# A change to a kernel

A Trainium2 kernel in raw Bass. Each change is traced through the code before it is run; then its result is given, and at the end why.

## The inputs

From the reference program:

~~~python
kernel_name = 'mk_decoder_preln_d2_seqx_r8_d2a8e2'
~~~

The reference program's inputs, by name, type and shape:

~~~text
x: float32 [16, 128, 128]
ctx_512: float32 [16, 120, 64]
L0_attn_W_in: float32 [128, 512]
L0_attn_W_delta: float32 [256, 256]
L0_attn_b_delta: float32 [256]
L0_attn_W_B: float32 [256, 16]
L0_attn_W_C: float32 [256, 16]
L0_attn_A_log: float32 [256, 16]
L0_attn_D_param: float32 [256]
L0_attn_W_out: float32 [256, 128]
L0_xattn_Wq: float32 [128, 128]
L0_xattn_bq: float32 [128]
L0_xattn_Wk: float32 [64, 128]
L0_xattn_bk: float32 [128]
L0_xattn_Wv: float32 [64, 128]
L0_xattn_bv: float32 [128]
L0_ffn_w_router: float32 [128, 8]
L0_ffn_w1: float32 [8, 128, 256]
L0_ffn_w3: float32 [8, 128, 256]
L0_ffn_w2: float32 [8, 256, 128]
L0_ffn_sw1: float32 [128, 256]
L0_ffn_sw3: float32 [128, 256]
L0_ffn_sw2: float32 [256, 128]
L1_attn_omega: float32 [1, 1, 256]
L1_attn_Win: float32 [512, 128]
L1_attn_Wl: float32 [256, 256]
L1_attn_bl: float32 [256]
L1_attn_Wv: float32 [256, 256]
L1_attn_bv: float32 [256]
L1_attn_Wout: float32 [128, 256]
L1_xattn_Wq: float32 [128, 128]
L1_xattn_bq: float32 [128]
L1_xattn_Wk: float32 [64, 128]
L1_xattn_bk: float32 [128]
L1_xattn_Wv: float32 [64, 128]
L1_xattn_bv: float32 [128]
L1_xattn_Wo: float32 [128, 128]
L1_xattn_bo: float32 [128]
L1_ffn_gate_wi: float32 [128, 512]
L1_ffn_gate_bi: float32 [512]
L1_ffn_gate_wo: float32 [512, 128]
L1_ffn_gate_bo: float32 [128]
L1_ffn_exp_wi: float32 [8, 128, 512]
L1_ffn_exp_bi: float32 [8, 512]
L1_ffn_exp_wo: float32 [8, 512, 128]
L1_ffn_exp_bo: float32 [8, 128]
~~~

## The kernel

This version passes the check below. Parts that the changes do not touch are left out, as marked.

~~~python
import numpy as np
import concourse.bass as bass
from concourse import mybir
from contextlib import ExitStack
F32 = mybir.dt.float32
BF16 = mybir.dt.bfloat16
F32R = mybir.dt.float32r
ALU = mybir.AluOpType
ACT = mybir.ActivationFunctionType
AX = mybir.AxisListType
P = 128
B, T, D = 16, 128, 128
N = B * T
GB = 4
NG = B // GB
GT = GB * T
DI = 256
HI = DI // P
NS = 16
LK, DC = 120, 64
E = 8
# ... lines 22 to 25 left out
NH, DK = 16, 8
HQ = 4
EPS = 1e-5
SELU_L = 1.0507009873554805
# ... lines 30 to 33 left out
def decoder_program(nc, a, out):
    with ExitStack() as ctx:
# ... lines 36 to 40 left out
        X = sb("X", [P, B, D])
        LN = sb("LN", [P, 2, N])
        xn = LN[:, 0, :].rearrange("p (b d) -> p b d", b=B)
        xnT = LN[:, 1, :]
        stats = sb("stats", [P, B, 6])
        mv = sb("mv", [P, B, 2])
        rstd = sb("rstd", [P, B])
        mhalf = sb("mhalf", [P, B])
        ident = sb("ident", [P, P])
        ones = sb("ones", [P, P])
        sel = sb("sel", [3 * 32, 32, P], BF16)
        bc3 = sb("bc3", [3 * 32, N], BF16)
# ... lines 53 to 56 left out
        router = sb("router", [P, 6, B, E])
        cw0 = sb("cw0", [P, B, E + 1])
        cw1 = sb("cw1", [P, B, E])
        small = sb("small", [P, 4, B])
        coef = sb("coef", [P, 4, HI])
# ... lines 62 to 86 left out
        xhl = sb("xhl", [P, 2, N], F32R)
        whl = sb("whl", [P, 2, 2, GT], F32R)
        with nc.sbuf_tensor("G", [P, 6, HI, N], F32) as G:
            pass
        qhl = sb("qhl", [P, HI, N], F32R)
        sb("over_G1_to_G4", [P, 4, HI, N])
        kz = sb("kz", [P, 2, 2, HQ * LK], F32R)
# ... lines 94 to 104 stand in the diff
            "w_done", "dots_in", "vl_done", "r_dot", "r_s", "r_r", "r_acc", "r_g", "r_h", "r_lm", "g1_ready", "d_out", "d_res",
            "hq_mm", "hq_ev", "hq_lo", "hk_mm", "hk_ev", "hk_split", "hv_mm", "hv_ev", "bo_mm", "bo_ev", "bo_add", "kz_ready", "vz_ready",
            "hs_mm", "hs_sub", "hs_exp", "hs_inv", "hs_norm", "ht_mm", "ht_ev", "ho_mm", "ho_ev", "hw_mm", "hw_res",
# ... lines 108 to 117 left out
                self.eng.wait_ge(self.s, self.n)
# ... lines 119 to 124 stand in the diff
        gb = lambda g: slice(g * GB, (g + 1) * GB)
        GBUF = lambda i: G[:, i, :, :]
        uT, zT, dT, duT = (GBUF(i) for i in range(4))
        yT = GBUF(4)
        tmpT = GBUF(5)
# ... lines 130 to 134 left out
        kT = G[:, 0, 1, 0:B * LK].rearrange("p (b k) -> p b k", b=B)
        vS = G[:, 1, 0, :].rearrange("p (b d) -> p b d", b=B)
# ... lines 137 to 160 left out
        def bank(i, n=1):
            return ps[:, i:i + n, :]
# ... lines 163 to 169 stand in the diff
            def load(s, pairs):
                for name, src in pairs:
                    sp.dma_start(w[name][:], src).then_inc(S[s], 16)
            load("w_mamba", (("W_in", tiles(a["W_in"])), ("W_delta", half(a["W_delta"])), ("b_delta", a["b_delta"]),
                             ("W_BC", half(a["W_BC"])), ("A_log", half(a["A_log"])), ("D_param", a["D_param"]),
                             ("W_out", half(a["W_out"])), ("omega", a["omega"])))
            load("w_ctx", (("ctxT", a["ctxT"]), ("Wq0", a["Wq0"]), ("bq0", a["bq0"]), ("Wk0", a["Wk0"]),
                           ("Wv0", a["Wv0"]), ("router0", a["router0"])))
            load("w_lru", (("Win1", tiles(a["Win1"])), ("Wl", half(a["Wl"])), ("bl", a["bl"]),
                           ("Wv", half(a["Wv"])), ("bv", a["bv"]), ("Wout1", half(a["Wout1"]))))
            load("w_att", (("Wq1", a["Wq1"]), ("bq1", a["bq1"]), ("Wk1", a["Wk1"]), ("Wv1", a["Wv1"]),
                           ("Wo1", a["Wo1"]), ("bo1", row(a["bo1"]))))
            load("w_gate", (("gate_wi", tiles(a["gate_wi"])), ("gate_bi", a["gate_bi"]),
                            ("gate_wo", half(a["gate_wo"])), ("gate_bo", row(a["gate_bo"])),
                            ("exp_bi", a["exp_bi"]), ("exp_bo", a["exp_bo"])))
# ... lines 185 to 200 left out
            for e in range(E):
                if e >= 2:
                    sp.wait_ge(S["down1"], NG * (e - 1))
                expert1(e % 2, "w_e1b" if e % 2 else "w_e1a", e)
            for g in range(NG):
                sp.wait_ge(S["res1"], NG * (E - 1) + g + 1)
                sp.dma_start(out.rearrange("b t d -> t b d")[:, gb(g), :], X[:, gb(g), :]).then_inc(S["out_sent"], 16)
            sp.wait_ge(S["out_sent"], 16 * NG)
        @block.gpsimd
# ... lines 210 to 222 stand in the diff
                part = sel[32 * k:32 * k + 32, :, :]
                step(gp.affine_select(out=part, in_=part, compare_op=ALU.not_equal, fill=1.0, base=0,
                                      pattern=[[-1, 32], [0, P]], channel_multiplier=1))
# ... lines 226 to 228 left out
            step(gp.affine_select(out=tri[:], in_=tri[:], compare_op=ALU.is_gt, fill=0.0, base=0,
                                  pattern=[[1, E], [-1, E]], channel_multiplier=0))
            for r in range(P // 32):
                part = hmask[32 * r:32 * r + 32, :]
                step(gp.affine_select(out=part, in_=part, compare_op=ALU.is_ge, fill=0.0, base=0,
# ... lines 234 to 246 stand in the diff
                    i, j = g * NS + n, n % 2
                    pool.wait_ge(S["b_copied"], i + 1)
                    if i >= 2:
                        pool.wait_ge(S["scanned"], i - 1)
                    gp.tensor_tensor(
                        dBu[:, j, :].rearrange("p (h n) -> p h n", h=HI), duT[:, :, gcols(g)],
                        Bsb[:, j:j + 1, :].broadcast_to([P, HI, GT]), ALU.mult).then_inc(S["drive"], 1)
# ... lines 254 to 306 left out
            for b in range(B):
# ... lines 308 to 315 left out
                for q in range(2):
                    hh = slice(8 * q, 8 * q + 8)
# ... lines 318 to 323 stand in the diff
            split(N_GATE, w["gate_wi"][:].rearrange("p m n -> p (m n)"))
            def split_e1(e):
                pool.wait_ge(S["w_e1b" if e % 2 else "w_e1a"], 32 * (e // 2 + 1))
                if e >= 2:
                    pool.wait_ge(S["up1_mm"], M1 * NG * (e - 1))
# ... lines 329 to 352 stand in the diff
                    sc.activation(dst[:, m % HI, gcols(g)], bank(4 + m)[:, 0, :], ACT.Silu).then_inc(S["in_silu"], 1)
            for g in range(NG):
                for m in range(HI):
# ... lines 356 to 364 stand in the diff
                    act.wait_ge(S["drive"], i - 1)
                sc.copy(Bsb[:, i % 2, :], bank(4)[:, 0, :]).then_inc(S["b_copied"], 1)
            b_copy(0)
            for g in range(NG):
                act.wait_ge(S["dl_done"], 2 * g + 1)
                for n in range(NS):
# ... lines 371 to 373 left out
                    if i >= 2:
                        act.wait_ge(S["scanned"], i - 1)
                    for m in range(HI):
                        sc.activation(
# ... lines 378 to 390 stand in the diff
                    sc.activation(pr[:, g * GB + b, :], bank(g)[:, 0, b * LK:(b + 1) * LK], ACT.Exp,
# ... lines 392 to 399 stand in the diff
                    act.wait_ge(S["up_mm"], k + 1)
# ... lines 401 to 409 stand in the diff
                for m in range(4):
                    act.wait_ge(S["xz_mm"], 4 * g + m + 1)
                    sc.copy((xi if m < HI else z1)[:, m % HI, gcols(g)], bank(4 + m)[:, 0, :]).then_inc(S["xz_ev"], 1)
# ... lines 413 to 447 left out
            for b in range(-1, B):
                if b >= 1:
                    head_out_copy(b - 1)
                for q in range(2):
# ... lines 452 to 457 left out
                    if b + 1 < B:
# ... lines 459 to 462 left out
                        sc.activation(e1[:, 8 * q:8 * q + 8, :], p1[:, 8 * q:8 * q + 8, :], ACT.Exp,
                                      scale=float(DK) ** -0.5).then_inc(S["hs_exp"], 1)
            head_out_copy(B - 1)
            xnT_copy(5)
            def selu(i, slot, banks, lin_bias, exp_bias, mm_s, act_s):
                for m in range(M1):
                    act.wait_ge(S[mm_s], M1 * i + m + 1)
                    sc.activation(G[:, 0, slot, m * GT:(m + 1) * GT], banks[:, m, :], ACT.Exp, bias=exp_bias[m])
                    sc.activation(G[:, 1, slot, m * GT:(m + 1) * GT], banks[:, m, :], ACT.Relu, bias=lin_bias[m],
                                  scale=SELU_L).then_inc(S[act_s], 1)
# ... lines 473 to 485 left out
        @block.vector
# ... lines 487 to 508 stand in the diff
                step(v.tensor_tensor(pair[:, 0], vo, vb, ALU.is_equal))
                step(v.tensor_tensor(pair[:, 1], vo, vb, ALU.is_gt))
                tb = tri[:].unsqueeze(1).broadcast_to([P, B, E, E])
                step(v.tensor_tensor(pair[:, 0], pair[:, 0], tb, ALU.mult))
                step(v.tensor_tensor(pair[:, 0], pair[:, 0], pair[:, 1], ALU.add))
                step(v.tensor_reduce(router[:, 2], pair[:, 0], AX.X, ALU.add))
                step(v.tensor_scalar(router[:, 3], router[:, 2], 1.5, None, ALU.is_lt))
                step(v.tensor_tensor(router[:, 4], router[:, 3], val, ALU.mult))
# ... lines 517 to 551 stand in the diff
                    dve.wait_ge(S["decay"], HI * i + HI)
                    dve.wait_ge(S["drive"], i + 1)
                    v.tensor_tensor_scan(hst[:, j, :], bank(2 * j, 2).rearrange("p h n -> p (h n)"), dBu[:, j, :], 0.0,
                                         ALU.mult, ALU.add).then_inc(S["scanned"], 1)
                    dve.wait_ge(S["scanned"], i + 1)
                    dve.wait_ge(S["c_bcast"], i + 1)
                    if i >= 2:
                        dve.wait_ge(S["y_acc"], i - 1)
# ... lines 560 to 576 stand in the diff
                                ALU.max, negate=True).then_inc(S["sc_max"], 1)
# ... lines 578 to 600 stand in the diff
                for b in range(GB):
# ... lines 602 to 605 left out
            for i in range((E + 1) * NG + 1):
                if i < (E + 1) * NG:
                    if i >= 2:
                        dve.wait_ge(S["down0"], i - 1)
                    for m in range(M0):
# ... lines 611 to 626 stand in the diff
                    dve.wait_ge(S["v2_mm"], HI * g + m + 1)
                    v.tensor_scalar(vv[:, m, gcols(g)], bank(2 - 2 * m)[:, 0, :], w["bv"][:, m:m + 1], None, ALU.add)\
                        .then_inc(S["v2_ev"], 1)
                dve.wait_ge(S["v2_ev"], HI * (g + 1))
                v.tensor_tensor(sq[:, :, gcols(g)], vv[:, :, gcols(g)], vv[:, :, gcols(g)], ALU.mult).then_inc(S["sq_done"], 1)
# ... lines 632 to 652 left out
            def to_next(t, k):
                src = lamvl.rearrange("p i h (b t) -> p i h b t", b=B)[:, :, :, :, bass.ds(t + 1, 1)]
# ... lines 655 to 678 left out
            for t in range(T - UR + 1, T):
                advance(t, t % UR, last=t == T - 1)
            dve.wait_ge(S["r_h"], T - 1)
# ... lines 682 to 693 stand in the diff
                                       ALU.add, ALU.subtract).then_inc(S["hq_lo"], 1)
            def head_sums(b, q):
# ... lines 696 to 700 left out
                v.reciprocal(small[:, 3, hh], small[:, 2, hh]).then_inc(S["hs_inv"], 1)
            for b in range(B + 2):
                for q in range(2):
                    if q == 0 and 1 <= b <= B:
                        head_sums(b - 1, 1)
                    if b < B:
# ... lines 707 to 716 left out
                        ins.then_inc(S["hs_sub"], 1)
                    if q and b < B:
                        head_sums(b, 0)
                if b >= 2:
                    c = b - 2
                    dve.wait_ge(S["hw_mm"], c + 1)
# ... lines 723 to 730 stand in the diff
            def selu_sum(i, slot, a_s, h_s):
                dve.wait_ge(S[a_s], M1 * (i + 1))
                step(v.tensor_scalar(G[:, 0, slot, :], G[:, 0, slot, :], 1.0, 1.0, ALU.min, ALU.subtract))
                v.scalar_tensor_tensor(G[:, 2, slot, :], G[:, 0, slot, :], SELU_LA, G[:, 1, slot, :], ALU.mult,
                                       ALU.add).then_inc(S[h_s], 1)
# ... lines 736 to 766 left out
            for i in range(E * NG + 1):
# ... lines 768 to 771 left out
                if i >= 1:
                    if i > NG:
                        dve.wait_ge(S["res1"], i - NG)
                    add_expert(i - 1, cw1, (i - 1) // NG, "down1", "res1")
# ... lines 776 to 787 stand in the diff
                        ins = mm(bank(o)[:, 0, b * width:(b + 1) * width], lhs(k, b), rhs(k), start=k == 0, stop=k == ks - 1)
                return ins
            def up(out, n, m, g):
                for k, (i, j) in enumerate(PARTS):
# ... lines 792 to 808 stand in the diff
                        pe.wait_ge(S["dl_relu"], HI * (g - 2) + m + 1)
                    for k in range(HI):
# ... lines 811 to 821 stand in the diff
                   start=True, stop=True).then_inc(S[s], 1)
            def b_ahead(n, g, i):
                pe.wait_ge(S["b_copied"], i + 2)
                broadcast(4, n, g, "b_bcast")
            def c_row(n, g, i):
                pe.wait_ge(S["hc"], i)
                broadcast(5, n + NS, g, "c_bcast")
            def y_sum(i, j, last=False):
                pe.wait_ge(S["hc"], i + 1)
# ... lines 831 to 837 left out
            for g in range(NG):
# ... lines 839 to 852 left out
                y_sum(i0 + NS - 1, 1, last=True)
            for g in range(NG):
# ... lines 855 to 875 stand in the diff
                ins.then_inc(S["sc_mm"], 1)
            for g in range(NG):
                pe.wait_ge(S["sc_exp"], GB * (g + 1))
                pe.wait_ge(S["v_ev"], g + 1)
# ... lines 880 to 882 left out
            for g in range(NG):
                pe.wait_ge(S["pt_ev"], g + 1)
# ... lines 885 to 891 stand in the diff
                    ins = mm(bank(7)[:, 0, b * E:(b + 1) * E], xnT[:, b * T:(b + 1) * T], w["router0"][:], start=True, stop=True)
            ins.then_inc(S["rt_mm"], 1)
            for i in range((E + 1) * NG + 1):
                e, g = divmod(i, NG)
                if i < (E + 1) * NG:
                    if g == 0:
                        pe.wait_ge(S["w_split"], N_E0 + e + 1)
                    if i == 0:
                        pe.wait_ge(S["ln_lo"], 2 * NG)
# ... lines 901 to 907 left out
                if i >= 1:
                    c = i - 1
                    pe.wait_ge(S["hid0"], M0 * (c + 1))
                    if c >= 2:
                        pe.wait_ge(S["res0"], c - 1)
# ... lines 913 to 923 stand in the diff
                    up(bank(4 + m)[:, 0, :], N_WIN1, m, g).then_inc(S["xz_mm"], 1)
            def lam_or_v(g, wt, banks, done, freed):
                for m in range(HI):
# ... lines 927 to 931 left out
                    ins.then_inc(S[done], 1)
# ... lines 933 to 967 left out
            for g in range(NG):
                pe.wait_ge(S["g1_ready"], g + 1)
                down(g, HI, lambda k, b: nb[:, k, (g * GB + b) * T:(g * GB + b + 1) * T], lambda k: w["Wout1"][:, k, :], g)\
                    .then_inc(S["d_out"], 1)
            pe.wait_ge(S["w_att"], 16 * 6)
            for g in range(NG):
# ... lines 974 to 979 stand in the diff
                ins.then_inc(S["hv_mm"], 1)
            pe.wait_ge(S["hv_ev"], 1)
# ... lines 982 to 988 stand in the diff
            def head_scores(b, q):
# ... lines 990 to 1013 left out
            for b in range(B):
                for q in range(2):
# ... lines 1016 to 1023 left out
                    for h in range(8):
                        ins = nc.tensor.transpose(bank(4 + h // 4)[0:LK, 0, (h % 4) * T:(h % 4 + 1) * T], n1[:, 8 * q + h, :], ident[:])
# ... lines 1026 to 1032 stand in the diff
                for b in range(GB):
                    o = bank(4 + g)[:, 0, b * D:(b + 1) * D]
                    for m in range(M1):
                        mm(o, G[:, 2, g % 2, m * GT + b * T:m * GT + (b + 1) * T], w["gate_wo"][:, m, :], start=m == 0, stop=False)
                    ins = mm(o, ones[0:1, :], w["gate_bo"][:], start=False, stop=True)
# ... lines 1038 to 1049 stand in the diff
            pe.wait_ge(S["gl_cw"], 1)
            for g in range(NG):
# ... lines 1052 to 1081 left out
def kernel(**inputs):
# ... lines 1083 to 1103 left out
    for name, src in (("Win1", "Win"), ("Wl", "Wl"), ("Wv", "Wv"), ("Wout1", "Wout")):
# ... lines 1105 to 1116 left out
    res = nc.dram_tensor("out_0_dram", (B, T, D), F32, kind="ExternalOutput").ap()
# ... lines 1118 to 1120 left out
~~~

## The check

Each version is built for the chip and then run in the instruction-level simulator with its race detector on. The run must end, and the outputs must be finite and agree with the reference within bounds. A version can fail by a data race, a semaphore race, a deadlock, NaN or inf, wrong values, a read of memory that it has not written, or a refusal by the build. The simulator fills memory that was never written with NaN and refuses most reads of bytes that still belong to an earlier tile.

## Change 1, to the kernel above

~~~diff
--- before.py
+++ after.py
@@ -94,11 +94,11 @@
         ew1 = R[:, 0, :, :].rearrange("p s (w n) -> p s w n", w=2)
         S = {}
         for name in (
-            "x_in", "w_mamba", "w_ctx", "w_lru", "w_att", "w_gate", "w_e0a", "w_e0b", "w_e1a", "w_e1b", "out_sent",
-            "const", "const_step", "dve_step", "act_step", "pool_step",
+            "x_in0", "x_in1", "x_in2", "x_in3", "w_mamba", "w_ctx", "w_lru", "w_att", "w_gate", "w_e0a", "w_e0b", "w_e1a", "w_e1b", "out_sent",
+            "const", "const_rest", "dve_step", "act_step", "pool_step",
             "ln_stats", "ln_rstd", "ln_xn", "ln_tr", "ln_xnT", "ln_lo", "w_split",
-            "in_mm", "in_silu", "dl_mm", "dl_abs", "dl_relu", "dl_ln", "dl_done", "bc_mm", "bc_split",
-            "diag_ready", "b_bcast", "c_bcast", "decay", "b_copied", "drive", "scanned", "hc", "y_acc", "y_gated", "a_out", "a_res",
+            "in_mm", "in_silu", "dl_mm", "dl_abs", "dl_exp", "dl_relu", "dl_ln", "dl_done", "bc_mm", "bc_split",
+            "diag_ready", "b_bcast", "c_bcast", "decay_0", "decay", "b_copied", "drive", "scanned", "hc", "y_acc", "y_gated", "a_out", "a_res",
             "q_mm", "q_ev", "k_mm", "k_ev", "v_mm", "v_ev", "sc_mm", "sc_max", "sc_exp", "pt_mm", "pt_ev", "pv_mm", "pv_res",
             "rt_mm", "rt_sub", "rt_exp", "rt_cw", "up_mm", "silu0", "hid0", "down0", "res0",
             "xz_mm", "xz_ev", "l_mm", "l_ev", "v2_mm", "v2_ev", "lam_done", "z_silu", "sq_done", "vv_mm", "vv_read", "nb_done",
@@ -119,6 +119,7 @@
         block = ctx.enter_context(nc.Block())
         SPLIT = (0, 2, 3, 5)
         PARTS = ((0, 0), (0, 1), (1, 0))
+        ln_bank = lambda i, g: g + 4 * (i == 5)
         wslot = lambda n: (n + 1) % 2
         N_E0, N_WIN1, N_GATE, N_E1 = 1, E + 2, E + 3, E + 4
         gcols = lambda g: slice(g * GT, (g + 1) * GT)
@@ -163,7 +164,7 @@
         @block.sync
         def _(sp):
             for g in range(NG):
-                sp.dma_start(X[:, gb(g), :], a["x"].rearrange("b t d -> t b d")[:, gb(g), :]).then_inc(S["x_in"], 16)
+                sp.dma_start(X[:, gb(g), :], a["x"].rearrange("b t d -> t b d")[:, gb(g), :]).then_inc(S[f"x_in{g}"], 16)
             half = lambda ap: ap.rearrange("(k p) n -> p k n", p=P)
             row = lambda ap: ap.rearrange("(o n) -> o n", o=1)
             tiles = lambda ap: ap.rearrange("p (m n) -> p m n", n=P)
@@ -210,13 +211,20 @@
         def _(pool):
             step = Chain(pool, S["pool_step"])
             gp = nc.gpsimd
-            def rstd_of_ln(i):
-                pool.wait_ge(S["ln_stats"], i + 1)
-                gp.tensor_tensor(rstd[:], small[:, 0, :], mhalf[:], ALU.pow).then_inc(S["ln_rstd"], 1)
-            gp.memset(mhalf[:], -0.5)
+            def rstd_of_ln(i, groups=range(NG)):
+                for g in groups:
+                    pool.wait_ge(S["ln_stats"], i * NG + g + 1)
+                    gp.tensor_tensor(rstd[:, gb(g)], small[:, 0, gb(g)], mhalf[:, gb(g)], ALU.pow).then_inc(S["ln_rstd"], 1)
+            def split(n, src):
+                step(gp.tensor_copy(whl[:, wslot(n), 0], src))
+                gp.tensor_tensor(whl[:, wslot(n), 1], src, whl[:, wslot(n), 0].bitcast(F32), ALU.subtract).then_inc(S["w_split"], 1)
+            step(gp.memset(mhalf[:], -0.5))
             step(gp.memset(ident[:], 0.0))
-            step(gp.affine_select(out=ident[:], in_=ident[:], compare_op=ALU.not_equal, fill=1.0, base=0,
-                                  pattern=[[-1, P]], channel_multiplier=1))
+            gp.affine_select(out=ident[:], in_=ident[:], compare_op=ALU.not_equal, fill=1.0, base=0,
+                             pattern=[[-1, P]], channel_multiplier=1).then_inc(S["const"], 1)
+            rstd_of_ln(0)
+            pool.wait_ge(S["w_mamba"], 16 * 8)
+            split(0, w["W_in"][:].rearrange("p m n -> p (m n)"))
             gp.memset(ones[:], 1.0)
             step(gp.memset(sel[:], 0.0))
             for k in range(3):
@@ -234,13 +242,7 @@
                                       pattern=[[-DK, HQ]], channel_multiplier=1))
                 step(gp.affine_select(out=part, in_=part, compare_op=ALU.is_ge, fill=0.0, base=DK - 1,
                                       pattern=[[DK, HQ]], channel_multiplier=-1))
-            gp.memset(rstd[:], 0.0).then_inc(S["const"], 1)
-            def split(n, src):
-                step(gp.tensor_copy(whl[:, wslot(n), 0], src))
-                gp.tensor_tensor(whl[:, wslot(n), 1], src, whl[:, wslot(n), 0].bitcast(F32), ALU.subtract).then_inc(S["w_split"], 1)
-            pool.wait_ge(S["w_mamba"], 16 * 8)
-            split(0, w["W_in"][:].rearrange("p m n -> p (m n)"))
-            rstd_of_ln(0)
+            gp.memset(cw1[:], 0.0).then_inc(S["const_rest"], 1)
             for g in range(NG):
                 pool.wait_ge(S["dl_done"], 2 * g + 2)
                 for n in range(NS):
@@ -318,6 +320,8 @@
                     pool.wait_ge(S["hs_inv"], 2 * b + q + 1)
                     if b:
                         pool.wait_ge(S["ht_mm"], 2 * b - 1 + q)
+                    if q == 0 and b % GB == GB - 2 and b > GB:
+                        rstd_of_ln(5, (b // GB - 1,))
                     gp.tensor_tensor(n1[:, hh, :], e1[:, hh, :], small[:, 3, hh].unsqueeze(2).broadcast_to([P, 8, LK]), ALU.mult)\
                         .then_inc(S["hs_norm"], 1)
             pool.wait_ge(S["w_gate"], 16 * 6)
@@ -329,24 +333,30 @@
                 elif e == 1:
                     pool.wait_ge(S["gu_mm"], M1 * NG)
                 split(N_E1 + e, ew1[:, e % 2, 0])
-            rstd_of_ln(5)
+            rstd_of_ln(5, (NG - 1,))
             for e in range(E):
                 split_e1(e)
         @block.scalar
         def _(act):
             sc = nc.scalar
             step = Chain(act, S["act_step"])
-            def xnT_copy(i):
-                for g in range(NG):
+            def xnT_copy(i, groups=range(NG)):
+                for g in groups:
                     act.wait_ge(S["ln_tr"], i * NG + g + 1)
+                    src = bank(ln_bank(i, g))[:, 0, :]
                     if i == 2:
-                        sc.copy(xnT[:, gcols(g)], bank(g)[:, 0, :])
-                    sc.copy((xhl[:, 0] if i in SPLIT else xnT)[:, gcols(g)], bank(g)[:, 0, :]).then_inc(S["ln_xnT"], 1)
+                        sc.copy(xnT[:, gcols(g)], src)
+                    sc.copy((xhl[:, 0] if i in SPLIT else xnT)[:, gcols(g)], src).then_inc(S["ln_xnT"], 1)
             act.wait_ge(S["w_mamba"], 16 * 8)
             step(sc.activation(negA[:].rearrange("p h n -> p (h n)"), w["A_log"][:].rearrange("p h n -> p (h n)"), ACT.Exp))
             step(sc.mul(negA[:].rearrange("p h n -> p (h n)"), negA[:].rearrange("p h n -> p (h n)"), -1.0))
-            xnT_copy(0)
-            for g in range(NG):
+            step(sc.activation(coef[:, 1, :], w["omega"][:], ACT.Abs))
+            step(sc.activation(coef[:, 1, :], coef[:, 1, :], ACT.Exp, scale=-1.0))
+            sc.activation(coef[:, 1, :], coef[:, 1, :], ACT.Ln, bias=1.0).then_inc(S["omega_ln"], 1)
+            xnT_copy(0, (0,))
+            for g in range(NG):
+                if g + 1 < NG:
+                    xnT_copy(0, (g + 1,))
                 for m in range(4):
                     act.wait_ge(S["in_mm"], 4 * g + m + 1)
                     dst = uT if m < HI else zT
@@ -356,9 +366,11 @@
                     act.wait_ge(S["dl_mm"], HI * g + m + 1)
                     sc.activation(tmpT[:, m, gcols(g)], bank(2 * (g % 2) + m)[:, 0, :], ACT.Abs,
                                   bias=w["b_delta"][:, m:m + 1]).then_inc(S["dl_abs"], 1)
-            act.wait_ge(S["dl_abs"], HI * NG)
-            step(sc.activation(tmpT[:], tmpT[:], ACT.Exp, scale=-1.0))
-            sc.activation(tmpT[:], tmpT[:], ACT.Ln, bias=1.0).then_inc(S["dl_ln"], 1)
+                act.wait_ge(S["dl_abs"], HI * (g + 1))
+                sc.activation(tmpT[:, :, gcols(g)], tmpT[:, :, gcols(g)], ACT.Exp, scale=-1.0).then_inc(S["dl_exp"], 1)
+            for g in range(NG):
+                act.wait_ge(S["dl_exp"], g + 1)
+                sc.activation(tmpT[:, :, gcols(g)], tmpT[:, :, gcols(g)], ACT.Ln, bias=1.0).then_inc(S["dl_ln"], 1)
             def b_copy(i):
                 act.wait_ge(S["b_bcast"], i + 1)
                 if i >= 2:
@@ -378,13 +390,17 @@
                             bank(2 * j + m)[:, 0, :].rearrange("p (b t) -> p b t", b=GB)[:, :, 1:T],
                             dT[:, m, gcols(g)].rearrange("p (b t) -> p b t", b=GB)[:, :, 1:T], ACT.Exp,
                             scale=negA[:, m, n:n + 1]).then_inc(S["decay"], 1)
+            act.wait_ge(S["y_gated"], NG)
+            for g in range(NG):
+                act.wait_ge(S["k_mm"], g + 1)
+                sc.copy(kT[:, gb(g), :], bank(4 + g)[:, 0, 0:GB * LK].rearrange("p (b k) -> p b k", b=GB)).then_inc(S["k_ev"], 1)
+            for g in range(NG):
+                act.wait_ge(S["v_mm"], g + 1)
+                sc.copy(vS[0:LK, gb(g), :], bank(4 + g)[0:LK, 0, :].rearrange("p (b d) -> p b d", b=GB)).then_inc(S["v_ev"], 1)
             xnT_copy(1)
             for g in range(NG):
                 act.wait_ge(S["q_mm"], g + 1)
                 sc.activation(qT[:, gcols(g)], bank(4 + g)[:, 0, :], ACT.Identity, bias=w["bq0"][:, 0:1]).then_inc(S["q_ev"], 1)
-            for g in range(NG):
-                act.wait_ge(S["v_mm"], g + 1)
-                sc.copy(vS[0:LK, gb(g), :], bank(4 + g)[0:LK, 0, :].rearrange("p (b d) -> p b d", b=GB)).then_inc(S["v_ev"], 1)
             for g in range(NG):
                 act.wait_ge(S["sc_max"], g + 1)
                 for b in range(GB):
@@ -392,8 +408,6 @@
                                   bias=small[:, 1, g * GB + b:g * GB + b + 1],
                                   accum_out=small[:, 2, g * GB + b:g * GB + b + 1]).then_inc(S["sc_exp"], 1)
             xnT_copy(2)
-            act.wait_ge(S["rt_sub"], 1)
-            sc.activation(router[:, 1, :, :], router[:, 0, :, :], ACT.Exp).then_inc(S["rt_exp"], 1)
             for i in range((E + 1) * NG):
                 for m in range(M0):
                     k = M0 * i + m
@@ -401,9 +415,9 @@
                     if i >= 2:
                         act.wait_ge(S["hid0"], k + 1 - 2 * M0)
                     sc.activation(sh[:, i % 2, m * GT:(m + 1) * GT], bank(m)[:, 0, :], ACT.Silu).then_inc(S["silu0"], 1)
-            step(sc.activation(coef[:, 1, :], w["omega"][:], ACT.Abs))
-            step(sc.activation(coef[:, 1, :], coef[:, 1, :], ACT.Exp, scale=-1.0))
-            sc.activation(coef[:, 1, :], coef[:, 1, :], ACT.Ln, bias=1.0).then_inc(S["omega_ln"], 1)
+                if i == 0:
+                    act.wait_ge(S["rt_sub"], 1)
+                    sc.activation(router[:, 1, :, :], router[:, 0, :, :], ACT.Exp).then_inc(S["rt_exp"], 1)
             xnT_copy(3)
             act.wait_ge(S["coef_done"], 1)
             def xz_copy(g):
@@ -487,22 +501,33 @@
         def _(dve):
             v = nc.vector
             step = Chain(dve, S["dve_step"])
-            def layer_norm(i):
-                for b in range(B):
-                    v.bn_stats(stats[:, b, :], X[:, b, :]) if b < B - 1 else step(v.bn_stats(stats[:, b, :], X[:, b, :]))
-                for b in range(B):
-                    v.bn_aggr(mv[:, b, :], stats[:, b, :]) if b < B - 1 else step(v.bn_aggr(mv[:, b, :], stats[:, b, :]))
-                v.tensor_scalar(small[:, 0, :], mv[:, :, 1], EPS, None, ALU.add).then_inc(S["ln_stats"], 1)
-                dve.wait_ge(S["ln_rstd"], i + 1)
-                for b in range(B):
+            def ln_stats(i, g):
+                bs = range(g * GB, (g + 1) * GB)
+                for b in bs:
+                    ins = v.bn_stats(stats[:, b, :], X[:, b, :])
+                step(ins)
+                for b in bs:
+                    ins = v.bn_aggr(mv[:, b, :], stats[:, b, :])
+                step(ins)
+                v.tensor_scalar(small[:, 0, gb(g)], mv[:, gb(g), 1], EPS, None, ALU.add).then_inc(S["ln_stats"], 1)
+            def ln_norm(i, g):
+                dve.wait_ge(S["ln_rstd"], i * NG + g + 1)
+                for b in range(g * GB, (g + 1) * GB):
                     ins = v.tensor_scalar(xn[:, b, :], X[:, b, :], mv[:, b, 0:1], rstd[:, b:b + 1], ALU.subtract, ALU.mult)
-                    if b % GB == GB - 1:
-                        ins.then_inc(S["ln_xn"], 1)
-                if i in SPLIT:
-                    for g in range(NG):
-                        dve.wait_ge(S["ln_xnT"], i * NG + g + 1)
-                        v.tensor_tensor(xhl[:, 1, gcols(g)], bank(g)[:, 0, :], xhl[:, 0, gcols(g)].bitcast(F32), ALU.subtract)\
-                            .then_inc(S["ln_lo"], 1)
+                ins.then_inc(S["ln_xn"], 1)
+            def ln_lower(i, g):
+                dve.wait_ge(S["ln_xnT"], i * NG + g + 1)
+                v.tensor_tensor(xhl[:, 1, gcols(g)], bank(ln_bank(i, g))[:, 0, :], xhl[:, 0, gcols(g)].bitcast(F32),
+                                ALU.subtract).then_inc(S["ln_lo"], 1)
+            def layer_norm(i, complete):
+                for g in range(NG + 2):
+                    if g < NG:
+                        complete(g)
+                        ln_stats(i, g)
+                    if 1 <= g <= NG:
+                        ln_norm(i, g - 1)
+                    if g >= 2 and i in SPLIT:
+                        ln_lower(i, g - 2)
             def choose(val, cw):
                 vb = val.unsqueeze(3).broadcast_to([P, B, E, E])
                 vo = val.unsqueeze(2).broadcast_to([P, B, E, E])
@@ -517,35 +542,47 @@
                 step(v.tensor_reduce(small[:, 3, :], router[:, 4], AX.X, ALU.add))
                 step(v.reciprocal(small[:, 1, :], small[:, 3, :]))
                 return v.tensor_tensor(cw, router[:, 4], small[:, 1, :].unsqueeze(2).broadcast_to([P, B, E]), ALU.mult)
-            dve.wait_ge(S["x_in"], 16 * NG)
+            layer_norm(0, lambda g: dve.wait_ge(S[f"x_in{g}"], 16))
+            dve.wait_ge(S["w_mamba"], 16 * 8)
             dve.wait_ge(S["const"], 1)
-            layer_norm(0)
-            dve.wait_ge(S["w_mamba"], 16 * 8)
             for m in range(HI):
                 v.tensor_scalar(diagD[:, m, :], ident[:], w["D_param"][:, m:m + 1], None, ALU.mult).then_inc(S["diag_ready"], 1)
-            for g in range(NG):
+            step(v.tensor_scalar(coef[:, 0, :], w["omega"][:], 0.0, None, ALU.max))
+            dve.wait_ge(S["omega_ln"], 1)
+            step(v.tensor_tensor(coef[:, 3, :], coef[:, 0, :], coef[:, 1, :], ALU.add))
+            v.tensor_scalar(coef[:, 2, :], coef[:, 3, :], -8.0, None, ALU.mult).then_inc(S["coef_done"], 1)
+            def bc_split(g):
+                dve.wait_ge(S["bc_mm"], g + 1)
+                psBC = bank(4 + g)[0:2 * NS, 0, :]
+                rem = yT[0:2 * NS, 0, gcols(g)]
+                mid = yT[0:2 * NS, 1, gcols(g)].bitcast(BF16)[:, 0:GT]
+                step(v.tensor_copy(bc3[0:32, gcols(g)], psBC))
+                step(v.tensor_tensor(rem, psBC, bc3[0:32, gcols(g)], ALU.subtract))
+                step(v.tensor_copy(mid, rem))
+                v.tensor_copy(bc3[32:64, gcols(g)], mid)
+                v.tensor_tensor(bc3[64:96, gcols(g)], rem, mid, ALU.subtract).then_inc(S["bc_split"], 1)
+            def relu_delta(g):
                 for m in range(HI):
                     dve.wait_ge(S["dl_abs"], HI * g + m + 1)
                     v.tensor_scalar(dT[:, m, gcols(g)], bank(2 * (g % 2) + m)[:, 0, :], w["b_delta"][:, m:m + 1], 0.0,
                                     ALU.add, ALU.max).then_inc(S["dl_relu"], 1)
-            dve.wait_ge(S["bc_mm"], NG)
-            psBC = bank(4, 4)[0:2 * NS].rearrange("p g n -> p (g n)")
-            rem = yT[0:2 * NS, 0, :]
-            mid = yT[0:2 * NS, 1, :].bitcast(BF16)[:, 0:N]
-            step(v.tensor_copy(bc3[0:32, :], psBC))
-            step(v.tensor_tensor(rem, psBC, bc3[0:32, :], ALU.subtract))
-            step(v.tensor_copy(mid, rem))
-            v.tensor_copy(bc3[32:64, :], mid)
-            step(v.tensor_tensor(bc3[64:96, :], rem, mid, ALU.subtract))
-            for j in range(4):
-                ins = v.memset(bank(j)[:, 0, :].rearrange("p (b t) -> p b t", b=GB)[:, :, 0:1], 0.0)
-            ins.then_inc(S["bc_split"], 1)
-            dve.wait_ge(S["dl_ln"], 1)
-            dve.wait_ge(S["dl_relu"], HI * NG)
-            for g in range(NG):
+            def delta_and_drive(g):
+                dve.wait_ge(S["dl_ln"], g + 1)
+                dve.wait_ge(S["dl_relu"], HI * (g + 1))
                 v.tensor_tensor(dT[:, :, gcols(g)], dT[:, :, gcols(g)], tmpT[:, :, gcols(g)], ALU.add).then_inc(S["dl_done"], 1)
                 dve.wait_ge(S["dl_done"], 2 * g + 1)
                 v.tensor_tensor(duT[:, :, gcols(g)], dT[:, :, gcols(g)], uT[:, :, gcols(g)], ALU.mult).then_inc(S["dl_done"], 1)
+            bc_split(0)
+            bc_split(1)
+            for g in range(NG):
+                relu_delta(g)
+                if g + 2 < NG:
+                    bc_split(g + 2)
+            dve.wait_ge(S["dl_relu"], HI * NG)
+            for j in range(4):
+                ins = v.memset(bank(j)[:, 0, :].rearrange("p (b t) -> p b t", b=GB)[:, :, 0:1], 0.0)
+            ins.then_inc(S["decay_0"], 1)
+            delta_and_drive(0)
             for g in range(NG):
                 for n in range(NS):
                     i, j = g * NS + n, n % 2
@@ -560,17 +597,18 @@
                     v.tensor_tensor(hC[:, j, :].rearrange("p (h n) -> p h n", h=HI),
                                     hst[:, j, :].rearrange("p (h n) -> p h n", h=HI),
                                     bank(5).broadcast_to([P, HI, GT]), ALU.mult).then_inc(S["hc"], 1)
+                    if n == NS // 2 and g + 1 < NG:
+                        delta_and_drive(g + 1)
                 dve.wait_ge(S["y_acc"], (g + 1) * NS)
                 v.tensor_tensor(yT[:, :, gcols(g)], bank(6, 2), zT[:, :, gcols(g)], ALU.mult).then_inc(S["y_gated"], 1)
-            for g in range(NG):
-                dve.wait_ge(S["a_out"], g + 1)
-                v.tensor_tensor(X[:, gb(g), :], X[:, gb(g), :], bank(g)[:, 0, :].rearrange("p (b d) -> p b d", b=GB),
-                                ALU.add).then_inc(S["a_res"], 1)
-            dve.wait_ge(S["a_res"], NG)
-            layer_norm(1)
-            for g in range(NG):
-                dve.wait_ge(S["k_mm"], g + 1)
-                v.tensor_copy(kT[:, gb(g), :], bank(g)[:, 0, 0:GB * LK].rearrange("p (b k) -> p b k", b=GB)).then_inc(S["k_ev"], 1)
+            def add_out(done, res):
+                def complete(g):
+                    dve.wait_ge(S[done], g + 1)
+                    v.tensor_tensor(X[:, gb(g), :], X[:, gb(g), :], bank(g)[:, 0, :].rearrange("p (b d) -> p b d", b=GB),
+                                    ALU.add).then_inc(S[res], 1)
+                    dve.wait_ge(S[res], g + 1)
+                return complete
+            layer_norm(1, add_out("a_out", "a_res"))
             for g in range(NG):
                 dve.wait_ge(S["sc_mm"], g + 1)
                 v.tensor_reduce(small[:, 1, gb(g)], bank(g)[:, 0, 0:GB * LK].rearrange("p (b k) -> p b k", b=GB), AX.X,
@@ -578,23 +616,25 @@
             for g in range(NG):
                 dve.wait_ge(S["pt_mm"], g + 1)
                 v.tensor_copy(prT[0:LK, gb(g), :], bank(4 + g)[0:LK, 0, :].rearrange("p (b q) -> p b q", b=GB)).then_inc(S["pt_ev"], 1)
-            dve.wait_ge(S["sc_exp"], B)
-            step(v.reciprocal(small[:, 3, :], small[:, 2, :]))
-            for g in range(NG):
+            def add_attended(g):
+                dve.wait_ge(S["sc_exp"], GB * (g + 1))
+                step(v.reciprocal(small[:, 3, gb(g)], small[:, 2, gb(g)]))
                 dve.wait_ge(S["pv_mm"], g + 1)
                 for b in range(GB):
                     bi = g * GB + b
                     v.scalar_tensor_tensor(X[:, bi, :], bank(g)[:, 0, b * D:(b + 1) * D], small[:, 3, bi:bi + 1], X[:, bi, :],
                                            ALU.mult, ALU.add).then_inc(S["pv_res"], 1)
-            dve.wait_ge(S["pv_res"], B)
-            layer_norm(2)
-            dve.wait_ge(S["rt_mm"], 1)
-            lg = bank(7)[:, 0, 0:B * E].rearrange("p (b e) -> p b e", b=B)
-            step(v.tensor_reduce(small[:, 1, :], lg, AX.X, ALU.max))
-            v.tensor_tensor(router[:, 0], lg, small[:, 1, :].unsqueeze(2).broadcast_to([P, B, E]), ALU.subtract).then_inc(S["rt_sub"], 1)
-            dve.wait_ge(S["rt_exp"], 1)
-            choose(router[:, 1], cw0[:, :, 0:E]).then_inc(S["rt_cw"], 1)
-            dve.wait_ge(S["rt_cw"], 1)
+                dve.wait_ge(S["pv_res"], GB * (g + 1))
+            layer_norm(2, add_attended)
+            def choose_experts():
+                dve.wait_ge(S["rt_mm"], 1)
+                lg = bank(7)[:, 0, 0:B * E].rearrange("p (b e) -> p b e", b=B)
+                step(v.tensor_reduce(small[:, 1, :], lg, AX.X, ALU.max))
+                v.tensor_tensor(router[:, 0], lg, small[:, 1, :].unsqueeze(2).broadcast_to([P, B, E]), ALU.subtract)\
+                    .then_inc(S["rt_sub"], 1)
+                dve.wait_ge(S["rt_exp"], 1)
+                choose(router[:, 1], cw0[:, :, 0:E]).then_inc(S["rt_cw"], 1)
+                dve.wait_ge(S["rt_cw"], 1)
             def add_expert(i, cw, e, dn, rs):
                 g = i % NG
                 dve.wait_ge(S[dn], i + 1)
@@ -611,16 +651,21 @@
                         dve.wait_ge(S["silu0"], M0 * i + m + 1)
                         v.tensor_tensor(hidr[:, i % 2, m * GT:(m + 1) * GT], sh[:, i % 2, m * GT:(m + 1) * GT],
                                         bank(2 + m)[:, 0, :], ALU.mult).then_inc(S["hid0"], 1)
+                    if i == 0:
+                        choose_experts()
                 if i >= 1:
                     if i > NG:
                         dve.wait_ge(S["res0"], i - NG)
                     add_expert(i - 1, cw0, (i - 1) // NG, "down0", "res0")
-            dve.wait_ge(S["res0"], (E + 1) * NG)
-            layer_norm(3)
-            step(v.tensor_scalar(coef[:, 0, :], w["omega"][:], 0.0, None, ALU.max))
-            dve.wait_ge(S["omega_ln"], 1)
-            step(v.tensor_tensor(coef[:, 3, :], coef[:, 0, :], coef[:, 1, :], ALU.add))
-            v.tensor_scalar(coef[:, 2, :], coef[:, 3, :], -8.0, None, ALU.mult).then_inc(S["coef_done"], 1)
+                if i > E * NG:
+                    g = i - 1 - E * NG
+                    dve.wait_ge(S["res0"], i)
+                    ln_stats(3, g)
+                    if g:
+                        ln_norm(3, g - 1)
+            ln_norm(3, NG - 1)
+            for g in range(NG):
+                ln_lower(3, g)
             tok = lambda buf, g: buf[:, :, gcols(g)].rearrange("p h (b t) -> p h b t", b=GB)
             def v_and_square(g):
                 for m in range(HI):
@@ -682,12 +727,7 @@
             dve.wait_ge(S["z_silu"], HI)
             for g in range(NG):
                 v.tensor_tensor(nb[:, :, gcols(g)], xi[:, :, gcols(g)], z1[:, :, gcols(g)], ALU.mult).then_inc(S["g1_ready"], 1)
-            for g in range(NG):
-                dve.wait_ge(S["d_out"], g + 1)
-                v.tensor_tensor(X[:, gb(g), :], X[:, gb(g), :], bank(g)[:, 0, :].rearrange("p (b d) -> p b d", b=GB),
-                                ALU.add).then_inc(S["d_res"], 1)
-            dve.wait_ge(S["d_res"], NG)
-            layer_norm(4)
+            layer_norm(4, add_out("d_out", "d_res"))
             for g in range(NG):
                 dve.wait_ge(S["hq_ev"], g + 1)
                 v.scalar_tensor_tensor(qhl[:, 1, gcols(g)], bank(4 + g)[:, 0, :], w["bq1"][:, 0:1], qhl[:, 0, gcols(g)].bitcast(F32),
@@ -723,8 +763,15 @@
                     if c == 0:
                         dve.wait_ge(S["bo_add"], 1)
                     v.tensor_tensor(X[:, c, :], X[:, c, :], bank(7)[:, 0, 0:P], ALU.add).then_inc(S["hw_res"], 1)
-            dve.wait_ge(S["hw_res"], B)
-            layer_norm(5)
+                    if c % GB == GB - 1:
+                        dve.wait_ge(S["hw_res"], c + 1)
+                        ln_stats(5, c // GB)
+                    elif c % GB == GB - 2 and c > GB:
+                        ln_norm(5, c // GB - 1)
+            for g in range(NG - 1):
+                ln_lower(5, g)
+            ln_norm(5, NG - 1)
+            ln_lower(5, NG - 1)
             dve.wait_ge(S["w_gate"], 16 * 6)
             v.tensor_scalar(ebs[:, 0, :], w["gate_bi"][:], SELU_L, None, ALU.mult)
             v.tensor_scalar(ebs[:, 1:, :], w["exp_bi"][:], SELU_L, None, ALU.mult).then_inc(S["coef_sp"], 1)
@@ -776,12 +823,11 @@
         @block.tensor
         def _(pe):
             mm = nc.tensor.matmul
-            def transpose_xn(i):
-                for g in range(NG):
-                    pe.wait_ge(S["ln_xn"], i * NG + g + 1)
-                    for b in range(GB):
-                        ins = nc.tensor.transpose(bank(g)[:, 0, b * T:(b + 1) * T], xn[:, g * GB + b, :], ident[:])
-                    ins.then_inc(S["ln_tr"], 1)
+            def transpose_xn(i, g):
+                pe.wait_ge(S["ln_xn"], i * NG + g + 1)
+                for b in range(GB):
+                    ins = nc.tensor.transpose(bank(ln_bank(i, g))[:, 0, b * T:(b + 1) * T], xn[:, g * GB + b, :], ident[:])
+                ins.then_inc(S["ln_tr"], 1)
             def down(i, ks, lhs, rhs, o, width=D):
                 for b in range(GB):
                     for k in range(ks):
@@ -792,17 +838,24 @@
                     ins = mm(out, whl[:, wslot(n), i, m * P:(m + 1) * P], xhl[:, j, gcols(g)], start=k == 0, stop=k == 2)
                 return ins
             pe.wait_ge(S["const"], 1)
-            transpose_xn(0)
+            transpose_xn(0, 0)
             pe.wait_ge(S["w_mamba"], 16 * 8)
-            pe.wait_ge(S["w_split"], 1)
-            for g in range(NG):
+            for g in range(NG):
+                if g + 1 < NG:
+                    transpose_xn(0, g + 1)
+                pe.wait_ge(S["w_split"], 1)
                 pe.wait_ge(S["ln_lo"], g + 1)
                 for m in range(4):
                     if g:
                         pe.wait_ge(S["in_silu"], 4 * g - 3 + m)
                     up(bank(4 + m)[:, 0, :], 0, m, g).then_inc(S["in_mm"], 1)
             for g in range(NG):
-                pe.wait_ge(S["in_silu"], 4 * g + 4)
+                pe.wait_ge(S["in_silu"], 4 * (NG - 1) + g + 1)
+                pe.wait_ge(S["in_silu"], 4 * g + HI)
+                for k in range(HI):
+                    ins = mm(bank(4 + g)[0:2 * NS, 0, :], w["W_BC"][:, k, :], uT[:, k, gcols(g)], start=k == 0, stop=k == HI - 1)
+                ins.then_inc(S["bc_mm"], 1)
+            for g in range(NG):
                 for m in range(HI):
                     if g >= 2:
                         pe.wait_ge(S["dl_abs"], HI * (g - 2) + m + 1)
@@ -811,11 +864,8 @@
                         ins = mm(bank(2 * (g % 2) + m)[:, 0, :], w["W_delta"][:, k, m * P:(m + 1) * P], uT[:, k, gcols(g)],
                                  start=k == 0, stop=k == HI - 1)
                     ins.then_inc(S["dl_mm"], 1)
-            for g in range(NG):
-                for k in range(HI):
-                    ins = mm(bank(4 + g)[0:2 * NS, 0, :], w["W_BC"][:, k, :], uT[:, k, gcols(g)], start=k == 0, stop=k == HI - 1)
-                ins.then_inc(S["bc_mm"], 1)
-            pe.wait_ge(S["bc_split"], 1)
+            pe.wait_ge(S["const_rest"], 1)
+            pe.wait_ge(S["bc_split"], NG)
             pe.wait_ge(S["diag_ready"], HI)
             def broadcast(bank_i, r, g, s):
                 mm(bank(bank_i)[:, 0, :], sel[:, r, :], bc3[:, gcols(g)],
@@ -855,21 +905,24 @@
                 pe.wait_ge(S["y_gated"], NG)
                 down(g, HI, lambda k, b: yT[:, k, (g * GB + b) * T:(g * GB + b + 1) * T], lambda k: w["W_out"][:, k, :], g)\
                     .then_inc(S["a_out"], 1)
-            transpose_xn(1)
             pe.wait_ge(S["w_ctx"], 16 * 6)
             for g in range(NG):
-                pe.wait_ge(S["ln_xnT"], NG + g + 1)
-                mm(bank(4 + g)[:, 0, :], w["Wq0"][:], xnT[:, gcols(g)], start=True, stop=True).then_inc(S["q_mm"], 1)
-            for g in range(NG):
-                mm(bank(g)[:, 0, 0:GB * LK], w["Wk0"][:], w["ctxT"][:, gb(g), :].rearrange("p b k -> p (b k)"),
+                mm(bank(4 + g)[:, 0, 0:GB * LK], w["Wk0"][:], w["ctxT"][:, gb(g), :].rearrange("p b k -> p (b k)"),
                    start=True, stop=True).then_inc(S["k_mm"], 1)
             for g in range(NG):
-                pe.wait_ge(S["q_ev"], g + 1)
+                pe.wait_ge(S["k_ev"], g + 1)
                 for b in range(GB):
                     ins = mm(bank(4 + g)[0:LK, 0, b * D:(b + 1) * D], w["ctxT"][:, g * GB + b, :], w["Wv0"][:], start=True, stop=True)
                 ins.then_inc(S["v_mm"], 1)
-            for g in range(NG):
-                pe.wait_ge(S["k_ev"], g + 1)
+            for g in range(NG + 1):
+                if g < NG:
+                    transpose_xn(1, g)
+                if g:
+                    pe.wait_ge(S["v_ev"], g)
+                    pe.wait_ge(S["ln_xnT"], NG + g)
+                    mm(bank(3 + g)[:, 0, :], w["Wq0"][:], xnT[:, gcols(g - 1)], start=True, stop=True).then_inc(S["q_mm"], 1)
+            for g in range(NG):
+                pe.wait_ge(S["q_ev"], g + 1)
                 for b in range(GB):
                     bi = g * GB + b
                     ins = mm(bank(g)[:, 0, b * LK:(b + 1) * LK], qT[:, bi * T:(bi + 1) * T], kT[:, bi, :], start=True, stop=True)
@@ -885,7 +938,8 @@
                 for b in range(GB):
                     ins = mm(bank(g)[:, 0, b * D:(b + 1) * D], prT[0:LK, g * GB + b, :], vS[0:LK, g * GB + b, :], start=True, stop=True)
                 ins.then_inc(S["pv_mm"], 1)
-            transpose_xn(2)
+            for g in range(NG):
+                transpose_xn(2, g)
             for g in range(NG):
                 pe.wait_ge(S["ln_xnT"], 2 * NG + g + 1)
                 for b in range(g * GB, (g + 1) * GB):
@@ -913,11 +967,14 @@
                     sl = (c // NG) % 2
                     down(c, M0, lambda k, b: hidr[:, c % 2, k * GT + b * T:k * GT + (b + 1) * T],
                          lambda k: ew0[:, sl, 2, k * D:(k + 1) * D], 4 + c % 2).then_inc(S["down0"], 1)
-            transpose_xn(3)
+            for g in range(NG):
+                transpose_xn(3, g)
             pe.wait_ge(S["w_lru"], 16 * 6)
             pe.wait_ge(S["w_split"], N_WIN1 + 1)
             def xz(g):
                 pe.wait_ge(S["ln_lo"], 2 * NG + g + 1)
+                if g == 0:
+                    pe.wait_ge(S["res0"], (E + 1) * NG)
                 for m in range(4):
                     if g:
                         pe.wait_ge(S["xz_ev"], 4 * g - 3 + m)
@@ -974,6 +1031,7 @@
                 mm(bank(4 + g)[:, 0, 0:GB * LK], w["Wk1"][:], w["ctxT"][:, gb(g), :].rearrange("p b k -> p (b k)"),
                    start=True, stop=True).then_inc(S["hk_mm"], 1)
             for g in range(NG):
+                transpose_xn(4, g)
                 pe.wait_ge(S["hk_ev"], g + 1)
                 for b in range(GB):
                     ins = mm(bank(4 + g)[0:LK, 0, b * D:(b + 1) * D], w["ctxT"][:, g * GB + b, :], w["Wv1"][:], start=True, stop=True)
@@ -982,7 +1040,6 @@
             mm(bank(4)[:, 0, 0:P], ones[0:1, :], w["bo1"][:], start=True, stop=True).then_inc(S["bo_mm"], 1)
             pe.wait_ge(S["hv_ev"], NG)
             pe.wait_ge(S["bo_ev"], 1)
-            transpose_xn(4)
             for g in range(NG):
                 pe.wait_ge(S["ln_xnT"], 4 * NG + g + 1)
                 mm(bank(4 + g)[:, 0, :], w["Wq1"][:], xnT[:, gcols(g)], start=True, stop=True).then_inc(S["hq_mm"], 1)
@@ -1026,7 +1083,8 @@
                     ins.then_inc(S["ht_mm"], 1)
             head_values(B - 1)
             head_out(B - 1)
-            transpose_xn(5)
+            for g in range(NG - 1):
+                transpose_xn(5, g)
             pe.wait_ge(S["w_gate"], 16 * 6)
             def logits(g):
                 pe.wait_ge(S["g_hid"], g + 1)
@@ -1038,12 +1096,15 @@
                 ins.then_inc(S["gl_mm"], 1)
             pe.wait_ge(S["w_split"], N_GATE + 1)
             for g in range(NG):
+                pe.wait_ge(S["ln_lo"], 3 * NG + g + 1)
                 if g == 0:
-                    pe.wait_ge(S["ln_lo"], 4 * NG)
+                    pe.wait_ge(S["hs_sub"], 2 * B)
                 for m in range(M1):
                     if g:
                         pe.wait_ge(S["g_act"], M1 * (g - 1) + m + 1)
                     up(bank(m)[:, 0, :], N_GATE, m, g).then_inc(S["gu_mm"], 1)
+                if g == 0:
+                    transpose_xn(5, NG - 1)
                 if g:
                     logits(g - 1)
             logits(NG - 1)
~~~

### Trace

1. Hunks in order.
   - Semaphores: `x_in0..3`, `const_rest`, `dl_exp`, `decay_0` are new. `ln_bank` sends LN 5 to banks 4..7. One x semaphore per group.
   - Pool: `rstd_of_ln` per group, split(0) moved forward, final memset now on `cw1`, LN 5 groups 0..2 inside the head loop.
   - ACT: `coef` logs early, `xnT_copy(0)` interleaved with silu, Exp/Ln per group, kT and vS copies right after `y_gated`, router Exp after the first silu.
   - DVE: LN cut into stats, norm and lower; `bc_split` per group; `delta_and_drive`; residuals inside LN; LN 3 and LN 5 inside their producer loops.
   - PE: transposes per group, BC before delta, K/V before LN 1, new waits on `res0` and `hs_sub`, and the last transpose inside the gate.

2. LN 0 start. The old wait was 64 on one semaphore; now group g waits 16 on `x_in{g}`, with one DMA each. That is a full count, so the data has landed. Pool finishes `mhalf` with a step before `rstd_of_ln(0)`. `ident` carries `const`, and PE and DVE both wait on it before use. `ones`, `sel` and `tri` come later. Can a reader be early? PE waits `const_rest` before `broadcast`; DVE reads `tri` only after `rt_mm`, which PE issues later. Closed for these.

3. LN 0 pipeline, checked for a cycle. DVE order: stats0; stats1, norm0; stats2, norm1, lower0; stats3, norm2, lower1; norm3, lower2; lower3. lower0 needs ACT copy 0, which needs PE transpose 0, which needs `ln_xn` 1: available. PE then transposes group 1 (`ln_xn` 2, before lower0) and waits `ln_lo` 1. ACT copies group 1, then takes silu of group 0. In the middle, PE g=2 transposes group 3 after norm3, which is before lower2. At g=3 no transpose remains and `ln_lo` 4 arrives. No cycle.

4. BC and delta. BC g=0 waits `in_silu` 13: bank 4's last reader (group 3, m=0) is finished. g=3 waits 16, freeing bank 7. Delta writes banks 0..3; PE has already seen `ln_lo` 4, so the transposes there have been read. DVE does bc_split 0, 1, relu 0, bc_split 2, relu 1, bc_split 3, relu 2, relu 3. PE delta g=2 needs relu and abs of g=0, neither of which needs a later delta. In `bc_split`, `mid` takes 512 bf16 elements of its group's 512 fp32 columns: in bounds. PE requires `bc_split` 4 before overwriting banks 4 and 5.

5. `decay_0` is incremented and never waited. Can ACT's decay writes meet the memsets in banks 0..3? ACT waits `dl_done` 1, incremented by the DVE add after the memsets; the VectorE queue is strict FIFO in the Trainium skill's PSUM page, and the kernel generally lets the last increment cover earlier operations. PE delta writes are finished through `dl_relu` 8. The memset is ordered.

6. Scan. At n=8 of group 0, DVE runs `delta_and_drive(1)`: it waits `dl_ln` 2 and `dl_relu` 4, and writes columns 512..1023 of dT and duT. Pool and ACT are reading columns 0..511. ACT's group 1 waits `dl_done` 3 and Pool's waits 4. Group 3 is prepared at g=2 and nothing is called at g=3. `tmpT` now lives longer; whether a scan buffer shares it depends on left-out lines.

7. Early K and V. `kT` overlays uT half 1 and `vS` overlays zT half 0. ACT waits `y_gated` 4, covering z reads, and `k_mm`, behind all PE reads of uT; PE matmuls complete in program order. V waits `k_ev` g+1 for its bank. Q for group 0 uses `bank(3+1)`=4 after `v_ev` 1; the last uses bank 7 after `v_ev` 4. ACT performs K, V, then xnT; PE issues both before the transposes. Scores overwrite bank g after q, hence after the xnT copy. No cycle appears.

8. LN 1, 2 and 4 residuals. Each `complete(g)` waits for its X write before stats. A transpose into bank g waits `ln_xn`, so the residual read of that bank is over. LN 2 waits `pv_res` 4, 8, 12, 16. For LN 4, PE now transposes before V, so Pool must reach `rstd_of_ln(4)` without needing `hv_ev`; that call is left out and proves nothing either way.

9. Router and MoE. ACT does silu i=0, then waits `rt_sub`; DVE does both `hid0` of i=0, then `choose_experts`. ACT is free by then, and `cw0` is ready before add_expert(0). `pair`'s location is left out. At i=33 DVE adds output 32, waits `res0` 33, and takes stats of group 0; at i=36 it takes stats 3, norm 2, then norm 3. Bank 4..5 reuse by xz waits `res0` 36, replacing the removed full wait. Banks 0..3 are released by the last `hid0`.

10. LN 5. c=3 gives stats 0, c=6 norm 0, c=14 norm 2, c=15 stats 3. Pool takes rstd 0, 1, 2 at b=6, 10, 14; stats arrive at DVE b=5, 9, 13, before Pool's required `hs_inv` of those b. Group 3 follows split(N_GATE). PE transposes groups 0..2 into banks 4..6, then gate up g=0 waits `ln_lo` 13, then group 3 goes into bank 7. DVE runs lower 0..2 first, then norm 3, so PE gets `ln_xn` 24 before it needs `g_act`. Could ACT block in `xnT_copy(5)` on group 3? PE supplies it before waiting on ACT's selu. Bank 7's X reads precede norm 3. logits(0) follows `ln_lo` 14, and logits(3) follows 16, so their banks are free.

11. Every traced semaphore has one incrementing engine, and the new names carry consistent counts. The riskiest new access is the transpose of LN 5 group 3 into bank 7, closed by `ln_xn` 24 behind the last `hw_res`. The remaining exposure is aliasing of LN, `tmpT` or `pair`, and Pool's order, in unprinted lines. No printed line leads to a failure, so the forecast is a pass.

Verdict before the run: it passes the check (chance of passing: 78 in 100).

### Result

The version passed the check.

## Why change 1 passed

A near version deadlocked:

~~~text
DeadlockException: Deadlock detected!
simulate(): machine quiescent with 50 timeline(s) still parked — deadlock:
  core 0 I-214: parked on SemWait { wait: SyncWait { sync_type: semaphore, id: 133, ant_name: Some("dl_done"), wait_mode: sem_ge_imm, wait_value: Some(2), wait_reg: None }, receive_overhead_ns: 8 }
  core 0 I-2623: parked on SemWait { wait: SyncWait { sync_type: semaphore, id: 123, ant_name: Some("ln_xnT"), wait_mode: sem_ge_imm, wait_value: Some(4), wait_reg: None }, receive_overhead_ns: 7 }
[cut]
~~~

From that version to this one:

~~~diff
--- before.py
+++ after.py
@@ -341,6 +341,6 @@
             sc = nc.scalar
             step = Chain(act, S["act_step"])
-            def xnT_copy(i):
-                for g in range(NG):
+            def xnT_copy(i, groups=range(NG)):
+                for g in groups:
                     act.wait_ge(S["ln_tr"], i * NG + g + 1)
                     src = bank(ln_bank(i, g))[:, 0, :]
@@ -354,6 +354,8 @@
             step(sc.activation(coef[:, 1, :], coef[:, 1, :], ACT.Exp, scale=-1.0))
             sc.activation(coef[:, 1, :], coef[:, 1, :], ACT.Ln, bias=1.0).then_inc(S["omega_ln"], 1)
-            xnT_copy(0)
-            for g in range(NG):
+            xnT_copy(0, (0,))
+            for g in range(NG):
+                if g + 1 < NG:
+                    xnT_copy(0, (g + 1,))
                 for m in range(4):
                     act.wait_ge(S["in_mm"], 4 * g + m + 1)
@@ -407,6 +409,4 @@
                                   accum_out=small[:, 2, g * GB + b:g * GB + b + 1]).then_inc(S["sc_exp"], 1)
             xnT_copy(2)
-            act.wait_ge(S["rt_sub"], 1)
-            sc.activation(router[:, 1, :, :], router[:, 0, :, :], ACT.Exp).then_inc(S["rt_exp"], 1)
             for i in range((E + 1) * NG):
                 for m in range(M0):
@@ -416,4 +416,7 @@
                         act.wait_ge(S["hid0"], k + 1 - 2 * M0)
                     sc.activation(sh[:, i % 2, m * GT:(m + 1) * GT], bank(m)[:, 0, :], ACT.Silu).then_inc(S["silu0"], 1)
+                if i == 0:
+                    act.wait_ge(S["rt_sub"], 1)
+                    sc.activation(router[:, 1, :, :], router[:, 0, :, :], ACT.Exp).then_inc(S["rt_exp"], 1)
             xnT_copy(3)
             act.wait_ge(S["coef_done"], 1)
~~~

The easiest place to break is the first LayerNorm's loop between PE and ACT. At g = 1 PE runs `pe.wait_ge(S["in_silu"], 4 * g - 3 + m)`, which is 1 for m = 0. It transposes group 3 only later, at g = 2.

Here ACT takes only group g + 1 through `xnT_copy(0, (g + 1,))` before the silus of group g. After copy 1 it therefore raises `in_silu` to 4, and PE can go on.

The near version ran the whole `xnT_copy(0)` first. ACT needed `ln_tr` 4, PE needed `in_silu` 1, and neither could move. The message fits. DVE's last `ln_lower` is parked on `ln_xnT` 4, because only three copies were made. The other printed wait, `dl_done` 2, is likely Pool's `2 * g + 2` at g = 0, a follower. The ACT and PE waits are in the part cut from the message, so that pair is read from the code. The rule comes from the code: two in-order streams may not each wait for a later step of the other.

The differing lines hold a second cycle, not run. With `rt_sub` awaited before the first silu, ACT would wait for `choose_experts()`, which DVE reaches only after `silu0`. The passing version moves that wait behind silu i = 0.

The trace in hindsight. The forecast was right. Step 3 decided it: it ran the three queues and found copy 1 ahead of the silus of group 0. It left out the edge that makes it necessary to take the silus of group 0 before copy 3, PE's `in_silu` wait of 1 at g = 1, so the closure was thinner than it looked. Step 9 closed the router order properly.

Step 5 leaned on strict FIFO plus what "the kernel generally lets" happen for the memsets. The check accepts that order, but the pass settles nothing about the chip. Steps 6, 8 and 9 left open the aliasing of `tmpT`, Pool's call for LN 4 and the place of `pair`. The pass settles these for the simulator only.

To carry over. When a per-group pipeline replaces a full pass, list for each engine which group it must finish before its next wait, and check that no other engine supplies that group only after a wait on a later step of this one, bank-reuse waits such as `in_silu` included.
